# A change to a kernel

A Trainium2 kernel in raw Bass. Each change is traced through the code before it is run; then its result is given, and at the end why.

## The inputs

From the reference program:

~~~python
kernel_name = 'mk_sandwich_d1_jaxref_r8_2b6a85'
~~~

The reference program's inputs, by name, type and shape:

~~~text
L0_attn_hidden_states: float32 [2, 512, 256]
L0_attn_attention_mask: int32 [2, 512]
L0_attn_ln_g: float32 [256]
L0_attn_ln_b: float32 [256]
L0_attn_Wq: float32 [256, 256]
L0_attn_bq: float32 [256]
L0_attn_Wqa: float32 [256, 256]
L0_attn_bqa: float32 [256]
L0_attn_Wk: float32 [256, 256]
L0_attn_bk: float32 [256]
L0_attn_Wka: float32 [256, 256]
L0_attn_bka: float32 [256]
L0_attn_Wv: float32 [256, 256]
L0_attn_bv: float32 [256]
L0_ffn_Wr: float32 [16, 256]
L0_ffn_bias: float32 [16]
L0_ffn_Wg: float32 [16, 256, 128]
L0_ffn_Wu: float32 [16, 256, 128]
L0_ffn_Wd: float32 [16, 128, 256]
L0_ffn_sWg: float32 [256, 128]
L0_ffn_sWu: float32 [256, 128]
L0_ffn_sWd: float32 [128, 256]
~~~

## The kernel

This version passes the check below. Parts that the changes do not touch are left out, as marked.

~~~python
from contextlib import ExitStack
import concourse.bass as bass
from concourse import mybir
F32 = mybir.dt.float32
F32R = mybir.dt.float32r
BF16 = mybir.dt.bfloat16
I32 = mybir.dt.int32
U32 = mybir.dt.uint32
ALU = mybir.AluOpType
ACT = mybir.ActivationFunctionType
AX_X = mybir.AxisListType.X
P = 128
LN_EPS = 1e-5
TOPK_EPS = 1e-9
def block_kernel(nc, x, attn_w, misc, expert_w, out):
    B, S, D = x.shape
    T = B * S
    C = D // P
    NJ = T // P
    JB = S // P
    _, NX, EW = expert_w.shape
    E = NX - 1
    GU = 2 * P
    NCOL = 7
# ... lines 25 to 44 stand in the diff
        def sem(name):
# ... lines 46 to 57 stand in the diff
        col = sb("col", [P, NCOL * C + C * E + 1])
        bias_s = sb("bias_s", [P, 2, C])
        w_stage = sb("w_stage", [P, 2, EW])
        row_halves = rows[:].rearrange("p (b j) d -> p b (j d)", b=B)
        stages = [w_stage[:, 0], w_stage[:, 1], row_halves[:, 0, 0:EW], row_halves[:, 1, 0:EW]]
        w_hi = sb("w_hi", [P, NX, EW], F32R)
        w_lo = sb("w_lo", [P, NX, EW], F32R)
        r_hi = sb("r_hi", [P, C, E], F32R)
        r_lo = sb("r_lo", [P, C, E], F32R)
        xh = sb("xh", [P, RING, 2, C, P], F32R)
# ... lines 68 to 91 stand in the diff
        router = p_feat[:].rearrange("p c t -> p (c t)")
        rt = router[:, 0:12 * NJ * E].rearrange("p (n j e) -> p n j e", j=NJ, e=E)
# ... lines 94 to 107 stand in the diff
        WQ, WQA, WK, WKA, WV = range(5)
# ... lines 109 to 120 stand in the diff
        qa_psum, e_ready, sum_ready, log_ready, inv_ready = (sem(n) for n in ("qa_psum", "e_ready", "sum_ready", "log_ready", "inv_ready"))
        eq_ready, k_psum, mix_ready, v_psum, a_ready = (sem(n) for n in ("eq_ready", "k_psum", "mix_ready", "v_psum", "a_ready"))
        ka_psum = sem("ka_psum")
        w_hi_act = sem("w_hi_act")
        r_split, logits_t_psum, logits_t_ready = sem("r_split"), sem("logits_t_psum"), sem("logits_t_ready")
        w_lo_pool, w_lo_dve = sem("w_lo_pool"), sem("w_lo_dve")
        bias_ready = sem("bias_ready")
# ... lines 128 to 143 stand in the diff
        N_DVE = sum(who == DVE for _, who in plan)
        def expert_at(n):
            return (n - 1) % NX
        def fills(n):
            return sum(plan[m][0] == plan[n][0] for m in range(n + 1))
        def taken_by(who):
            return [n for n in range(NX) if plan[n][1] == who]
        def wait_stage_free(engine, n):
            last = [m for m in range(n) if plan[m][0] == plan[n][0]]
            if last:
                who = plan[last[-1]][1]
                engine.wait_ge(w_lo_dve if who == DVE else w_lo_pool, taken_by(who).index(last[-1]) + 1)
        def tok_tiles(dram, j0, n):
            return dram.rearrange("(j p) d -> p j d", p=P)[:, j0:j0 + n, :]
        x_rows = x.rearrange("b s d -> (b s) d")
        out_rows = out.rearrange("b s d -> (b s) d")
        ATT_BANKS = [(0, 1), (2, 3), (4, 5), (6, 7)]
# ... lines 161 to 168 left out
            for p in after:
                body(p)
        FIRST = SP_PAIRS
        STEPS_BEFORE = range(FIRST - 1, FIRST + 6)
        STEPS_AFTER = range(PAIRS - 2, PAIRS + 2)
# ... lines 174 to 184 stand in the diff
            JH = JB // 2
            def load_x(h):
                sp.dma_start(x_tok[:, h * JH:(h + 1) * JH], tok_tiles(x_rows, h * JH, JH)).then_inc(x_in[h], 16)
            load_x(0)
            load_x(1)
            sp.dma_start(col[:], misc).then_inc(col_in, 16)
            sp.dma_start(w_attn[:, 0:1], attn_w[:, 0:1]).then_inc(wq_in, 16)
            for h in range(2, 2 * B):
                load_x(h)
            sp.dma_start(w_attn[:, 1:3], attn_w[:, 1:3]).then_inc(wqk_in, 16)
            for n in range(NX):
                stage = plan[n][0]
                if stage >= 2 and fills(n) == 1:
                    sp.wait_ge(hT_psum, (stage - 1) * C)
                wait_stage_free(sp, n)
# ... lines 200 to 234 stand in the diff
                return bank[ATT_BANKS[pair][c]]
            def transposed(pair, b):
                for j in range(JB):
                    pe.wait_ge(hat_ready, b * JB + j + 1)
                    for c in range(C):
                        last = pe.transpose(att_bank(pair, c)[:, j * P:(j + 1) * P],
                                            rows[:, b * JB + j, c * P:(c + 1) * P], ident[:])
                        if j == JB - 1:
                            last.then_inc(hT_psum, 1)
            def project(w, src, ready, pair, b, done):
                for ic in range(C):
                    pe.wait_ge(ready, b * C + ic + 1)
                    for oc in range(C):
                        last = pe.matmul(att_bank(pair, oc)[:], w_attn[:, w, ic, oc * P:(oc + 1) * P],
                                         src[:, ic, b * S:(b + 1) * S], start=ic == 0, stop=ic == C - 1)
                        if ic == C - 1:
                            last.then_inc(done, 1)
            def keep_warm(n):
                for _ in range(n):
                    pe.matmul(bank[7][:], ones_bf[:], warm_rows, start=True, stop=True)
            pe.wait_ge(consts2, 2)
# ... lines 256 to 274 left out
            pe.wait_ge(e_ready, U)
# ... lines 276 to 278 left out
            def att_transposed(b, pair):
                pe.wait_ge(a_ready, (b + 1) * C)
                pe.wait_ge(e_ready, U + (b + 1) * C)
                for j in range(JB):
                    for c in range(C):
                        last = pe.transpose(bank[ATT_BANKS[pair][j // 2]][:, (j % 2) * D + c * P:(j % 2) * D + (c + 1) * P],
                                            e_feat[:, c, b * S + j * P:b * S + (j + 1) * P], ident[:])
                    if j % 2:
                        last.then_inc(aT_psum, 1)
            att_transposed(0, 0)
            att_transposed(1, 2)
            def tiles(p):
                return range(1) if (p - FIRST) * 2 + 1 == TILES_MAX else range(2)
            def turn(p, i=0):
                u, par = p % RING, p % 2
# ... lines 294 to 300 stand in the diff
                    for c in range(C):
                        src = rows[:, 2 * p + t, c * P:(c + 1) * P] if p < SP_PAIRS else x_tiles[:, u, t, c * P:(c + 1) * P]
                        last = pe.transpose(bank[2 + par][:, (t * C + c) * P:(t * C + c + 1) * P], src, ident[:])
                last.then_inc(t_done, 1)
            def gate_up(p, i=0):
# ... lines 306 to 310 left out
                for t in tiles(p):
                    dst = bank[4 + par][:, t * GU:(t + 1) * GU]
                    parts = [(a, w, c) for c in range(C) for a, w in ((xh, w_hi), (xh, w_lo))] + [(xl, w_hi, c) for c in range(C)]
                    for n, (a, w, c) in enumerate(parts):
                        last = pe.matmul(dst, a[:, u, t, c, :], w[:, bass.ds(experts[t], 1), c * GU:(c + 1) * GU],
                                         start=n == 0, stop=n == len(parts) - 1)
                last.then_inc(gu_done, 1)
            def turn_act(p, i=0):
                par = p % 2
                pe.wait_ge(act_done, i + p + 1)
                if p >= 2:
                    pe.wait_ge(al_done, i + p - 1)
                for t in tiles(p):
                    last = pe.transpose(bank[6 + par][:, t * P:(t + 1) * P], act_t[:, par, t, :], ident[:])
                last.then_inc(a_done, 1)
            def down(p, i=0):
                par = p % 2
                experts = tile_experts(p)
                pe.wait_ge(al_done, i + p + 1)
                if p >= 2:
                    pe.wait_ge(y_done[par], i // 2 + p // 2)
                for t in tiles(p):
                    dst = bank[par][:, t * D:(t + 1) * D]
                    parts = ((ah, w_hi), (ah, w_lo), (al, w_hi))
                    for n, (a, w) in enumerate(parts):
                        last = pe.matmul(dst, a[:, par, t, :], w[:, bass.ds(experts[t], 1), C * GU:C * GU + D],
                                         start=n == 0, stop=n == len(parts) - 1)
                last.then_inc(d_done, 1)
# ... lines 339 to 346 left out
            def logits(b):
                pe.wait_ge(lo_done, 2 * b + 2)
                parts = [(a, w, c) for c in range(C) for a, w in ((xh, r_hi), (xh, r_lo), (xl, r_hi))]
                for n, (a, w, c) in enumerate(parts):
                    last = pe.matmul(bank[6 + b][0:E, :], w[:, c, :], a[:, 2 * b:2 * b + 2, :, c, :].rearrange("e p t s -> e (p t) s"),
                                     start=n == 0, stop=n == len(parts) - 1)
                last.then_inc(logits_t_psum, 1)
            def logits_by_token(b):
                pe.wait_ge(logits_t_ready, b + 1)
                for j in range(b * JB, (b + 1) * JB):
                    last = pe.transpose(bank[0][:, j * E:(j + 1) * E], logits_t[:, j * P:(j + 1) * P], ident[0:E, 0:E])
                last.then_inc(logits_psum, 1)
            pe.wait_ge(r_split, 2)
            pe.wait_ge(x1_ready, JB)
# ... lines 361 to 370 left out
            pe.wait_ge(x1_ready, 2 * JB)
            pe.wait_ge(w_lo_pool, 1)
# ... lines 373 to 376 left out
            pe.matmul(bank[1][:, 0:NJ * E], earlier[:], flat, start=True, stop=False, skip_group_check=True)
            for j in range(1, NJ):
                last = pe.matmul(bank[1][:, j * E:NJ * E], ones_bf[:], flat[:, 0:(NJ - j) * E], start=False, stop=j == NJ - 1,
                                 skip_group_check=True)
            last.then_inc(rank_psum, 1)
# ... lines 382 to 389 stand in the diff
            gate_up(3)
            turn_act(2)
            down(1)
            turn_act(3)
            down(2)
# ... lines 395 to 403 stand in the diff
            def step(p, i=0):
                if FIRST <= p < PAIRS:
# ... lines 406 to 417 stand in the diff
            act.preload_act_table_set("natural_log_exp_and_others")
            def roots(n):
                act.wait_ge(var_ready, n)
                i, a = norm_order[n - 1]
                act.activation(ln_t[:, i, 1, a], ln_t[:, i, 0, a], ACT.Ln).then_inc(root_ln, 1)
                act.wait_ge(root_ln, n)
                act.activation(ln_t[:, i, 2, a], ln_t[:, i, 1, a], ACT.Exp, scale=-0.5).then_inc(root_ready, 1)
            def attention_norm(n, b):
                i, a = norm_order[n - 1]
                act.wait_ge(shift_ready, n - 2)
                for j in range(a.start, a.stop):
                    rows_psum = bank[ATT_BANKS[2 * b][(j % JB) // 2]][:, (j % 2) * D:(j % 2 + 1) * D]
                    act.activation(rows[:, j, 0:D], rows_psum, ACT.Identity, bias=ln_t[:, i, 6, j:j + 1],
                                   scale=ln_t[:, i, 5, j:j + 1]).then_inc(att_ready, 1)
            def normalise(n):
                i, a = norm_order[n - 1]
                act.wait_ge(shift_ready, n - 2)
                for j in range(a.start, a.stop):
                    act.activation(rows[:, j, 0:D], x_tok[:, j], ACT.Identity, bias=ln_t[:, i, 6, j:j + 1],
                                   scale=ln_t[:, i, 5, j:j + 1]).then_inc(xn_ready, 1)
# ... lines 438 to 474 left out
            def hi(p, i=0):
                u, par = p % RING, p % 2
                act.wait_ge(t_done, i + p + 1)
                if p >= RING:
                    act.wait_ge(gu_done, i + p - RING + 1)
                act.activation(xh[:, u].rearrange("p t c s -> p (t c s)"), bank[2 + par][:], ACT.Copy).then_inc(hi_done, 1)
            def silu(p, i=0):
                par = p % 2
                act.wait_ge(gu_done, i + p + 1)
                if p >= 2:
                    act.wait_ge(act_done, i + p - 1)
                act.activation(silu_t[:, par], bank[4 + par][:].rearrange("p (t g) -> p t g", t=2)[:, :, 0:P],
                               ACT.Silu).then_inc(silu_done, 1)
            def act_hi(p, i=0):
                par = p % 2
                act.wait_ge(a_done, i + p + 1)
                if p >= 2:
                    act.wait_ge(d_done, i + p - 1)
                act.activation(ah[:, par].rearrange("p t s -> p (t s)"), bank[6 + par][:, 0:2 * P], ACT.Copy).then_inc(ah_done, 1)
            def y_odd(p, i=0):
                if p % 2 == 0:
                    return
                u = p % RING
                act.wait_ge(d_done, i + p + 1)
                if p < SP_PAIRS:
# ... lines 500 to 506 stand in the diff
            affine(0)
            roots(2)
            split_hi(0, 2)
            query(0)
            affine(1)
# ... lines 512 to 530 left out
            act.wait_ge(w_lo_pool, NX - N_DVE)
            act.wait_ge(w_lo_dve, N_DVE)
# ... lines 533 to 541 left out
            hi(2)
            hi(3)
            logits_bias(0)
            logits_bias(1)
# ... lines 546 to 551 stand in the diff
            silu(2)
            act_hi(1)
            silu(3)
            act_hi(2)
            y_odd(1)
            act_hi(3)
# ... lines 558 to 590 stand in the diff
            def chain(ins):
                steps[0] += 1
                ins.then_inc(v_chain, 1)
                v.wait_ge(v_chain, steps[0])
            def statistics(n, srcs, scale, eps, ready=()):
                i, a = norm_order[n - 1]
                for t, src in enumerate(srcs):
                    if ready:
                        v.wait_ge(*ready[t])
                    last = v.bn_stats(stats[:, a.start + t, :], src)
                chain(last)
                finish_statistics(n, scale, eps)
            def finish_statistics(n, scale, eps):
                i, a = norm_order[n - 1]
                for j in range(a.start, a.stop):
                    last = v.bn_aggr(mv[:, i, j, :], stats[:, j, :])
                chain(last)
                v.tensor_scalar(ln_t[:, i, 0, a], mv[:, i, a, 1], scale, eps, ALU.mult, ALU.add).then_inc(var_ready, 1)
            def refine(n, want_shift=False):
                i, a = norm_order[n - 1]
                v.wait_ge(root_ready, n)
                chain(v.tensor_tensor(ln_t[:, i, 3, a], ln_t[:, i, 2, a], ln_t[:, i, 2, a], ALU.mult))
                chain(v.scalar_tensor_tensor(ln_t[:, i, 4, a], ln_t[:, i, 3, a], -0.5, ln_t[:, i, 0, a], ALU.mult, ALU.mult))
                chain(v.scalar_tensor_tensor(ln_t[:, i, 5, a], ln_t[:, i, 4, a], 1.5, ln_t[:, i, 2, a], ALU.add, ALU.mult))
                if want_shift:
                    v.scalar_tensor_tensor(ln_t[:, i, 6, a], mv[:, i, a, 0], -1.0, ln_t[:, i, 5, a], ALU.mult, ALU.mult).then_inc(shift_ready, 1)
# ... lines 617 to 644 left out
            def pool_query(b, pair):
                a = slice(b * S, (b + 1) * S)
                for c in range(C):
# ... lines 648 to 653 left out
                    v.scalar_tensor_tensor(m_feat[:, c, a], bank[ATT_BANKS[pair][c]][:], bk[:, c:c + 1], p_feat[:, c, a],
                                           ALU.add, ALU.mult).then_inc(mix_ready, 1)
            def pool_keys(b):
                a = slice(b * S, (b + 1) * S)
                for c in range(C):
                    n = b * C + c
                    v.wait_ge(inv_ready, U + n + 1)
                    v.wait_ge(eq_ready, U + n + 1)
                    chain(v.tensor_tensor(s_feat[:, c, a], m_feat[:, c, a], s_feat[:, c, a], ALU.mult))
                    chain(v.tensor_tensor_scan(p_feat[:, c, a], s_feat[:, c, a], s_feat[:, c, a], 0.0, ALU.add, ALU.bypass))
            def values(b, pair):
                a = slice(b * S, (b + 1) * S)
                for c in range(C):
                    v.wait_ge(v_psum, b * C + c + 1)
                    v.scalar_tensor_tensor(e_feat[:, c, a], bank[ATT_BANKS[pair][c]][:], bv[:, c:c + 1], p_feat[:, c, a],
                                           ALU.add, ALU.mult).then_inc(a_ready, 1)
            def att_rows(b, j):
                return bank[ATT_BANKS[2 * b][j // 2]][:, (j % 2) * D:(j % 2 + 1) * D]
            def att_statistics(n, b):
                v.wait_ge(aT_psum, 2 * b + 2)
                statistics(n, [att_rows(b, j) for j in range(JB)], 1.0, LN_EPS)
            def ffn_statistics(n, b):
                v.wait_ge(x1_ready, (b + 1) * JB)
                statistics(n, [x_tok[:, b * JB + j] for j in range(JB)], 1.0, LN_EPS)
# ... lines 678 to 686 stand in the diff
                par = p % 2
                v.wait_ge(silu_done, i + p + 1)
                if p >= 2:
                    v.wait_ge(a_done, i + p - 1)
                v.tensor_tensor(act_t[:, par], silu_t[:, par], bank[4 + par][:].rearrange("p (t g) -> p t g", t=2)[:, :, P:GU],
                                ALU.mult).then_inc(act_done, 1)
            def act_lo(p, i=0):
                par = p % 2
                v.wait_ge(ah_done, i + p + 1)
                v.tensor_tensor(al[:, par].rearrange("p t s -> p (t s)"), bank[6 + par][:, 0:2 * P],
                                ah[:, par].rearrange("p t s -> p (t s)").bitcast(F32), ALU.subtract).then_inc(al_done, 1)
            def y_even(p, i=0):
                if p % 2:
                    return
                u = p % RING
                v.wait_ge(d_done, i + p + 1)
                if p < SP_PAIRS:
# ... lines 704 to 710 stand in the diff
            pool_query(0, 1)
            split(3, 4)
            cumulate(0, 1)
            pool_query(1, 3)
# ... lines 715 to 735 left out
            v.wait_ge(logits_psum, B)
# ... lines 737 to 748 left out
            v.tensor_tensor(chosen[:], chosen_k[:, 0], chosen_k[:, 1], ALU.add).then_inc(chosen_ready, 1)
            v.tensor_tensor(rt[:, 1], logits, over_e(rs[:, 0]), ALU.subtract).then_inc(logits_ready, 1)
            v.tensor_tensor(rs[:, 6], rs[:, 3], rs[:, 0], ALU.subtract).then_inc(logits_ready, 1)
            chain(v.memset(before[:, 0:1], 0.0))
            v.wait_ge(rank_psum, 2)
            chain(v.tensor_scalar(ex[:, 0], bank[7][:, 256:256 + E], 1.0 / P, 0.5 - 0.5 / P, ALU.mult, ALU.add))
            chain(v.tensor_scalar(ex[:, 1], ex[:, 0], ROUND, -ROUND, ALU.add, ALU.add))
            chain(v.tensor_tensor_scan(before[:, 1:], ex[:, 1], ex[:, 1], 0.0, ALU.add, ALU.bypass))
            chain(v.scalar_tensor_tensor(rt[:, 10], over_j(before[:, 0:E]), float(P),
# ... lines 758 to 764 stand in the diff
            v.tensor_scalar(tile_e_i[:], tile_e[0:1, 0], float(E - 1), None, ALU.min).then_inc(tile_e_ready, 1)
            v.wait_ge(exp_ready, 2)
            chain(v.tensor_reduce(rs[:, 5], rt[:, 2], AX_X, ALU.add))
            chain(v.scalar_tensor_tensor(rs[:, 6], rs[:, 5], TOPK_EPS, rs[:, 4], ALU.mult, ALU.add))
# ... lines 769 to 776 stand in the diff
            y_even(0)
            gated(3)
            act_lo(2)
            act_lo(3)
# ... lines 781 to 821 stand in the diff
            g.affine_select(out=ident[:], in_=ident[:], compare_op=ALU.not_equal, fill=1.0, base=0,
# ... lines 823 to 834 stand in the diff
                for i, n in list(enumerate(pool_experts))[first:last]:
                    e = expert_at(n)
                    g.wait_ge(w_hi_act, i + 1)
                    g.tensor_tensor(w_lo[:, e], stages[plan[n][0]], w_hi[:, e].bitcast(F32), ALU.subtract).then_inc(w_lo_pool, 1)
            def weighted(which, b):
                src = m_feat if which else q_feat
                for c in range(C):
                    a = slice(b * S, (b + 1) * S)
                    g.wait_ge(e_ready, which * U + b * C + c + 1)
# ... lines 844 to 847 left out
                    g.tensor_tensor(src[:, c, a], e_feat[:, c, a], src[:, c, a], ALU.mult).then_inc(eq_ready, 1)
# ... lines 849 to 853 left out
            weighted(1, 0)
            split_lo(8, 9)
            weighted(1, 1)
            split_lo(9, NX)
# ... lines 858 to 899 stand in the diff
    from concourse.bass_utils import run_bass_kernel_spmd
    a = {n: np.asarray(v) for n, v in inputs.items()}
    x = np.ascontiguousarray(a["L0_attn_hidden_states"])
    D = x.shape[2]
    C = D // P
# ... lines 905 to 908 left out
    E = wr.shape[2]
# ... lines 910 to 926 left out
~~~

## The check

Each version is built for the chip and then run in the instruction-level simulator with its race detector on. The run must end, and the outputs must be finite and agree with the reference within bounds. A version can fail by a data race, a semaphore race, a deadlock, NaN or inf, wrong values, a read of memory that it has not written, or a refusal by the build. The simulator fills memory that was never written with NaN and refuses most reads of bytes that still belong to an earlier tile. The race detector takes semaphore waits and drains, with what follows from them, as order. Queue order serves between TensorE's matmuls and transposes, except in the row-tile case below; on another engine it does not order a compute instruction's write after an earlier compute instruction's read, whatever the distance. It also counts as data races, when nothing orders them, two engines on one PSUM bank and 32-partition quadrant, reads included; two matmuls from different row tiles of one tiling mode into one bank and quadrant; and two Pool instructions in which different Q7 cores both read or both write the same 16 partitions, the cores being counted from each operand's start partition. A wait on an engine's compute instruction covers its earlier compute instructions. Most reads of SBUF or PSUM bytes last written under another tensor's name are refused, padding included.

## Change 1, to the kernel above

~~~diff
--- before.py
+++ after.py
@@ -25,20 +25,17 @@
     K = 2
     TILES_MAX = (K * T) // P + E - 1
     TILES = TILES_MAX + TILES_MAX % 2
-    ROW = D + 1
     SP_PAIRS = NJ // 2
     PAIRS = SP_PAIRS + TILES // 2
     RING = 4
     U = B * C
     SCALE = 1.0 / float(D) ** 0.5
     WARM_START, WARM_FIRST, WARM_ROUTER, WARM_UP = 20, 5, 7, 9
-    OUT_GROUPS = 4
-    OG = NJ // OUT_GROUPS
+    OUT_GROUPS = [slice(j, j + 2) for j in range(0, NJ - 2, 2)] + [slice(NJ - 2, NJ - 1), slice(NJ - 1, NJ)]
     ROUND = 1.5 * 2.0 ** 23
-    NO_ROW = 1 << 20
     assert (TILES % 2, NJ % 2, (PAIRS - SP_PAIRS) % RING, SP_PAIRS % RING) == (0, 0, 0, 0)
-    slots = nc.dram_tensor("slots", (TILES * P, ROW), F32).ap()
-    routed = nc.dram_tensor("routed", (K * T, D), F32).ap()
+    normed = nc.dram_tensor("normed", (T, D), F32).ap()
+    y_slots = nc.dram_tensor("y_slots", (TILES * P, D), F32).ap()
     with ExitStack() as ctx:
         def sb(name, shape, dt=F32):
             return ctx.enter_context(nc.sbuf_tensor(name, shape, dt))
@@ -46,12 +43,11 @@
             return ctx.enter_context(nc.semaphore(name))
         bank = [ctx.enter_context(nc.psum_tensor(f"bank{i}", [P, 512], F32)) for i in range(8)]
         x_tok = sb("x_tok", [P, NJ, D])
-        rows = sb("rows", [P, NJ, ROW])
+        rows = sb("rows", [P, NJ, D])
         h_feat = sb("h_feat", [P, C, T])
         q_feat = sb("q_feat", [P, C, T])
         e_feat = sb("e_feat", [P, C, T])
-        s_mem = sb("s_mem", [P, RING * 2 * ROW])
-        s_feat = s_mem[:, 0:C * T].rearrange("p (c t) -> p c t", c=C)
+        s_feat = sb("s_feat", [P, C, T])
         p_feat = sb("p_feat", [P, C, T])
         m_feat = sb("m_feat", [P, C, T])
         w_attn = sb("w_attn", [P, 5, C, D])
@@ -68,24 +64,25 @@
         xl = sb("xl", [P, RING, 2, C, P], F32R)
         ah = sb("ah", [P, 2, 2, P], F32R)
         al = sb("al", [P, 2, 2, P], F32R)
-        x_tiles = s_mem[:].rearrange("p (r t d) -> p r t d", r=RING, t=2)
+        x_tiles = s_feat[:].rearrange("p c (r d) -> p (c r) d", d=2 * D).rearrange("p r (t d) -> p r t d", t=2)
         y_tiles = p_feat[:].rearrange("p c (r d) -> p (c r) d", d=2 * D).rearrange("p r (t d) -> p r t d", t=2)
         y_shared = q_feat[:].rearrange("p c (j d) -> p (c j) d", d=D)
         y_choice = [h_feat[:].rearrange("p c (j d) -> p (c j) d", d=D),
                     m_feat[:].rearrange("p c (j d) -> p (c j) d", d=D)]
         act_t = w_attn[:, 0].rearrange("p c (t i) -> p c t i", t=2)
         silu_t = w_attn[:, 1].rearrange("p c (t i) -> p c t i", t=2)
-        total = s_feat.rearrange("p c (j d) -> p (c j) d", d=D)
+        total = s_feat[:].rearrange("p c (j d) -> p (c j) d", d=D)
         result = e_feat[:].rearrange("p c (j d) -> p (c j) d", d=D)
         logits_t = m_feat[0:E, 0]
-        pad_row = sb("pad_row", [P, ROW])
         ident = sb("ident", [P, P])
         earlier = sb("earlier", [P, P], BF16)
         ones_bf = sb("ones_bf", [P, P], BF16)
-        idx_i = sb("idx_i", [P, E + TILES], I32)
-        idx_f = sb("idx_f", [P, E + TILES])
-        rev_e, tile_no = idx_f[:, 0:E], idx_f[:, E:]
-        row_no = sb("row_no", [P, K, NJ], I32)
+        N_IDX = E + TILES + P + K * NJ + 1
+        idx_i = sb("idx_i", [P, N_IDX], I32)
+        idx_f = sb("idx_f", [P, N_IDX])
+        rev_e, tile_no, pos_no = idx_f[:, 0:E], idx_f[:, E:E + TILES], idx_f[:, E + TILES:E + TILES + P]
+        tok_hi = idx_f[:, E + TILES + P:N_IDX - 1]
+        tok_lo = idx_f[:, N_IDX - 1:]
         stats = sb("stats", [P, NJ, 6])
         mv = sb("mv", [P, 4, NJ, 2])
         ln_t = sb("ln_t", [P, 4, 7, NJ])
@@ -94,14 +91,21 @@
         cmp = router[:, 12 * NJ * E:].rearrange("p (m e) -> p m e", e=E)
         chosen = sb("chosen", [P, NJ, E], BF16)
         warm_rows = ones_bf[:].rearrange("p (o i) -> p o i", o=1).to_broadcast([P, 4, P])
-        rs = w_attn[:, 2, 1, 0:10 * NJ].rearrange("p (n j) -> p n j", j=NJ)
-        ex = w_attn[:, 2, 1, 10 * NJ:10 * NJ + 4 * E].rearrange("p (n e) -> p n e", e=E)
+        rs = w_attn[:, 2, 1, 0:16 * NJ].rearrange("p (n j) -> p n j", j=NJ)
+        ex = w_attn[:, 2, 1, 16 * NJ:16 * NJ + 4 * E].rearrange("p (n e) -> p n e", e=E)
         before = w_attn[:, 2, 0, 4 * TILES:4 * TILES + E + 1]
         tile_e = w_attn[:, 2, 0, 0:4 * TILES].rearrange("p (n m) -> p n m", m=TILES)
         tile_e_i = sb("tile_e_i", [1, TILES], I32)
         slot_of = sb("slot_of", [P, K, NJ], U32)
         gate_w = sb("gate_w", [P, K, NJ])
-        slot_row = sb("slot_row", [P, TILES], U32)
+        token_of = sb("token_of", [P, TILES], U32)
+        KJ = K * NJ
+        one_hots = w_stage[:].rearrange("p s n -> p (s n)").bitcast(BF16)
+        pos_hot = one_hots[:, 0:KJ * P].rearrange("p (n s) -> p n s", s=P)
+        tile_lo = one_hots[:, KJ * P:KJ * (P + TILES)].rearrange("p (n m) -> p n m", m=TILES)
+        tile_hi = one_hots[:, KJ * (P + TILES):KJ * (P + 2 * TILES)].rearrange("p (n m) -> p n m", m=TILES)
+        tile_hot = e_feat[:, 0, 0:KJ * TILES].rearrange("p (n m) -> p n m", m=TILES)
+        assert KJ * (P + 2 * TILES) <= 4 * EW
         g_col, b_col, bq, bqa, bk, bka, bv = [col[:, i * C:(i + 1) * C] for i in range(NCOL)]
         wr = col[:, NCOL * C:NCOL * C + C * E].rearrange("p (c e) -> p c e", c=C)
         r_bias = col[0:E, NCOL * C + C * E:]
@@ -109,12 +113,12 @@
         x_in = [sem(f"x_in{h}") for h in range(2 * B)]
         col_in, wq_in, wqk_in, wrest_in = sem("col_in"), sem("wq_in"), sem("wqk_in"), sem("wrest_in")
         stage_in = [sem(f"stage_in{i}") for i in range(4)]
-        pad_made, pad_out = sem("pad_made"), sem("pad_out")
-        consts, consts2, row_nos = sem("consts"), sem("consts2"), sem("row_nos")
+        consts, consts2 = sem("consts"), sem("consts2")
         v_chain = sem("v_chain")
         var_ready, root_ln, root_ready = (sem(n) for n in ("var_ready", "root_ln", "root_ready"))
         shift_ready, out_normed = sem("shift_ready"), sem("out_normed")
-        total_ready, last_normed = sem("total_ready"), sem("last_normed")
+        first_added = sem("first_added")
+        total_ready = sem("total_ready")
         hat_ready = sem("hat_ready")
         hT_psum, hT_ready = sem("hT_psum"), sem("hT_ready")
         q_psum, q_ready = sem("q_psum"), sem("q_ready")
@@ -128,16 +132,16 @@
         aT_psum, att_ready, x1_ready, xn_ready = sem("aT_psum"), sem("att_ready"), sem("x1_ready"), sem("xn_ready")
         logits_psum, logits_ready, exp_ready = sem("logits_psum"), sem("logits_ready"), sem("exp_ready")
         chosen_ready, rank_psum, slot_ready, tile_e_ready = (sem(n) for n in ("chosen_ready", "rank_psum", "slot_ready", "tile_e_ready"))
-        rows_out = [[sem(f"rows_out{k}{b}") for b in range(B)] for k in range(K)]
-        id_ready, row_nos_kept, gates_ready = sem("id_ready"), sem("row_nos_kept"), sem("gates_ready")
+        gates_ready, normed_out = sem("gates_ready"), sem("normed_out")
+        tile_hot_ready, pos_hot_ready, tile_lo_ready, tile_hi_ready, token_psum, token_ready = (
+            sem(n) for n in ("tile_hot_ready", "pos_hot_ready", "tile_lo_ready", "tile_hi_ready", "token_psum", "token_ready"))
         xt_in = [sem(f"xt_in{u}") for u in range(RING)]
         t_done, hi_done, lo_done, gu_done, silu_done, act_done = (sem(n) for n in ("t_done", "hi_done", "lo_done", "gu_done", "silu_done", "act_done"))
         a_done, ah_done, al_done, d_done = (sem(n) for n in ("a_done", "ah_done", "al_done", "d_done"))
         y_done = [sem("y_done_even"), sem("y_done_odd")]
         y_out = [sem(f"y_out{u}") for u in range(RING)]
-        yc_in = [sem(f"yc_in{o}") for o in range(OUT_GROUPS)]
-        first_weighted, first_and_shared = sem("first_weighted"), sem("first_and_shared")
-        o_ready, o_out = [sem(f"o_ready{o}") for o in range(OUT_GROUPS)], sem("o_out")
+        yc_in = [[sem(f"yc_in{k}_{j}") for j in range(NJ)] for k in range(K)]
+        o_ready, o_out = [sem(f"o_ready{o}") for o in range(len(OUT_GROUPS))], sem("o_out")
         DVE, POOL = "dve", "pool"
         plan = [(0, POOL), (1, POOL), (2, DVE), (0, DVE), (1, DVE), (2, POOL), (3, POOL), (0, POOL), (1, DVE),
                 (2, POOL), (3, POOL), (0, POOL), (1, DVE), (2, POOL), (3, POOL), (0, POOL), (1, POOL)]
@@ -174,11 +178,7 @@
         N_IN, N_ATT, N_FFN, N_OUT = range(4)
         norm_order = [(i, slice(b * JB, (b + 1) * JB)) for i, b in
                       ((N_IN, 0), (N_IN, 1), (N_ATT, 0), (N_ATT, 1), (N_FFN, 0), (N_FFN, 1))]
-        norm_order += [(N_OUT, slice(b * JB, (b + 1) * JB)) for b in range(B)]
-        def add_x1(engine, tiles):
-            for j in tiles:
-                engine.wait_ge(out_normed, j + 1)
-                engine.tensor_tensor(result[:, j], total[:, j], x_tok[:, j], ALU.add).then_inc(o_ready[j // OG], 1)
+        norm_order += [(N_OUT, a) for a in OUT_GROUPS]
         block = ctx.enter_context(nc.Block())
         @block.sync
         def _(sp):
@@ -200,35 +200,20 @@
                 sp.dma_start(stages[stage], expert_w[:, expert_at(n)]).then_inc(stage_in[stage], 16)
                 if n == 3:
                     sp.dma_start(w_attn[:, 3:5], attn_w[:, 3:5]).then_inc(wrest_in, 16)
-            sp.wait_ge(pad_made, 2)
-            sp.dma_start(slots.rearrange("(m p) d -> p m d", p=P),
-                         pad_row[:].rearrange("p (o d) -> p o d", o=1).to_broadcast([P, TILES, ROW])
-                         ).then_inc(pad_out, 16)
-            for k in range(K):
-                for b in range(B):
-                    sp.wait_ge(rows_out[k][b], 16 * JB)
-            def load(p, i=0):
-                u = p % RING
-                if not (isinstance(i, int) and p < FIRST + RING):
-                    sp.wait_ge(row_nos_kept, i + p - RING - FIRST + 1)
-                sp.dma_start(x_tiles[:, u],
-                             slots.rearrange("(m t p) d -> m p t d", p=P, t=2)[bass.ds(i + p - FIRST, 1)]
-                             .rearrange("o p t d -> (o p) t d")).then_inc(xt_in[u], 16)
-            sp.wait_ge(inv_ready, 2 * U)
-            for p in range(FIRST, FIRST + RING):
-                load(p)
-            with sp.Fori(0, (PAIRS - FIRST) // RING - 1, 1) as i:
+            for b in range(B):
+                sp.wait_ge(xn_ready, (b + 1) * JB)
+                sp.dma_start(tok_tiles(normed, b * JB, JB), rows[:, b * JB:(b + 1) * JB]).then_inc(normed_out, 16)
+            def store(p, i=0):
+                sp.wait_ge(y_done[p % 2], i // 2 + p // 2 + 1)
+                sp.dma_start(y_slots.rearrange("(m t p) d -> m p t d", p=P, t=2)[bass.ds(i + p - FIRST, 1)]
+                             .rearrange("o p t d -> (o p) t d"), y_tiles[:, p % RING]).then_inc(y_out[p % RING], 16)
+            with sp.Fori(0, (PAIRS - FIRST) // RING, 1) as i:
                 for u in range(RING):
-                    load(FIRST + RING + u, i * RING)
-            for u in range(RING):
-                sp.wait_ge(y_out[u], 16 * sum(m // 2 % RING == u for m in range(TILES_MAX)))
-            for o in range(OUT_GROUPS):
-                for k in range(K):
-                    sp.dma_start(y_choice[k][:, o * OG:(o + 1) * OG], tok_tiles(routed, k * NJ + o * OG, OG)).then_inc(yc_in[o], 16)
-            for o in range(OUT_GROUPS):
-                sp.wait_ge(o_ready[o], OG)
-                sp.dma_start(tok_tiles(out_rows, o * OG, OG), result[:, o * OG:(o + 1) * OG]).then_inc(o_out, 16)
-            sp.wait_ge(o_out, 16 * OUT_GROUPS)
+                    store(FIRST + u, i * RING)
+            for o, a in enumerate(OUT_GROUPS):
+                sp.wait_ge(o_ready[o], a.stop - a.start)
+                sp.dma_start(tok_tiles(out_rows, a.start, a.stop - a.start), result[:, a]).then_inc(o_out, 16)
+            sp.wait_ge(o_out, 16 * len(OUT_GROUPS))
         @block.tensor
         def _(pe):
             def att_bank(pair, c):
@@ -294,7 +279,7 @@
                 if p < SP_PAIRS:
                     pe.wait_ge(xn_ready, 2 * p + 2)
                 else:
-                    pe.wait_ge(xt_in[u], 16 * ((p - FIRST) // RING + 1) + (i * (16 // RING)))
+                    pe.wait_ge(xt_in[u], 32 * ((p - FIRST) // RING + 1) + i * (32 // RING))
                 if p >= 2:
                     pe.wait_ge(lo_done, i + p - 1)
                 for t in tiles(p):
@@ -382,8 +367,17 @@
             for j in range(NJ):
                 last = pe.matmul(bank[7][:, 256:256 + E], ones_bf[:], chosen[:, j, :], start=j == 0, stop=j == NJ - 1)
             last.then_inc(rank_psum, 1)
+            pe.wait_ge(tile_lo_ready, 1)
+            pe.wait_ge(tile_hi_ready, 1)
+            for n in range(KJ):
+                pe.wait_ge(pos_hot_ready, n + 1)
+                for m, part in enumerate((tile_lo, tile_hi)):
+                    last = pe.matmul(bank[1][:, 256:256 + TILES], pos_hot[:, n], part[:, n], start=n + m == 0,
+                                     stop=n == KJ - 1 and m == 1)
+            last.then_inc(token_psum, 1)
             turn_act(0)
             gate_up(2)
+            pe.wait_ge(token_ready, 1)
             pe.wait_ge(slot_ready, 1)
             turn_act(1)
             down(0)
@@ -395,9 +389,6 @@
             down(3)
             pe.wait_ge(tile_e_ready, 1)
             load_experts(FIRST)
-            pe.wait_ge(al_done, SP_PAIRS)
-            pe.wait_ge(rows_out[K - 1][B - 1], 16 * JB)
-            keep_warm(WARM_UP)
             pe.wait_ge(w_lo_dve, N_DVE)
             pe.wait_ge(w_lo_pool, NX - N_DVE)
             turn(FIRST)
@@ -406,12 +397,12 @@
                     gate_up(p, i)
                 if FIRST <= p + 1 < PAIRS and p >= FIRST:
                     load_experts(p + 1, i)
+                if FIRST <= p - 2 < PAIRS:
+                    down(p - 2, i)
+                if FIRST <= p - 1 < PAIRS:
+                    turn_act(p - 1, i)
                 if p + 2 < PAIRS or not isinstance(i, int):
                     turn(p + 2, i)
-                if FIRST <= p - 1 < PAIRS:
-                    turn_act(p - 1, i)
-                if FIRST <= p - 2 < PAIRS:
-                    down(p - 2, i)
             routed_steps(pe, STEPS_BEFORE, step, STEPS_AFTER)
         @block.scalar
         def _(act):
@@ -500,7 +491,7 @@
                     act.activation(y_shared[:, 2 * p:2 * p + 2].rearrange("p t d -> p (t d)"), bank[1][:], ACT.Copy).then_inc(y_done[1], 1)
                     return
                 if p >= FIRST + RING:
-                    act.wait_ge(y_out[u], 32 * ((p - FIRST) // RING) + i * (32 // RING))
+                    act.wait_ge(y_out[u], 16 * ((p - FIRST) // RING) + i * (16 // RING))
                 act.activation(y_tiles[:, u].rearrange("p t d -> p (t d)"), bank[1][:], ACT.Copy).then_inc(y_done[1], 1)
             act.wait_ge(col_in, 16)
             roots(1)
@@ -546,6 +537,8 @@
             act.wait_ge(logits_ready, 2)
             act.activation(rt[:, 2], rt[:, 1], ACT.Exp).then_inc(exp_ready, 1)
             act.activation(rs[:, 4], rs[:, 6], ACT.Exp).then_inc(exp_ready, 1)
+            act.wait_ge(tile_hot_ready, 1)
+            act.activation(tile_lo, tile_hot, ACT.Copy, scale=tok_lo).then_inc(tile_lo_ready, 1)
             silu(0)
             silu(1)
             act_hi(0)
@@ -558,33 +551,23 @@
             y_odd(3)
             hi(FIRST)
             def step(p, i=0):
+                if FIRST <= p < PAIRS:
+                    silu(p, i)
+                if FIRST <= p - 2 < PAIRS:
+                    y_odd(p - 2, i)
+                if FIRST <= p - 1 < PAIRS:
+                    act_hi(p - 1, i)
                 if p + 2 < PAIRS or not isinstance(i, int):
                     hi(p + 2, i)
-                if FIRST <= p < PAIRS:
-                    silu(p, i)
-                if FIRST <= p - 1 < PAIRS:
-                    act_hi(p - 1, i)
-                if FIRST <= p - 2 < PAIRS:
-                    y_odd(p - 2, i)
             routed_steps(act, STEPS_BEFORE, step, STEPS_AFTER)
             act.preload_act_table_set("natural_log_exp_and_others")
-            act.wait_ge(gates_ready, 1)
-            def first_choices(o):
-                act.wait_ge(yc_in[o], 16 * K)
-                for j in range(o * OG, (o + 1) * OG):
-                    act.activation(y_choice[0][:, j], y_choice[0][:, j], ACT.Copy, scale=gate_w[:, 0, j:j + 1]
-                                   ).then_inc(first_weighted, 1)
-            def output_norm(b):
-                i, a = norm_order[6 + b]
-                act.wait_ge(shift_ready, 5 + b)
-                for j in range(a.start, min(a.stop, NJ - 1)):
+            for o in range(len(OUT_GROUPS)):
+                i, a = norm_order[6 + o]
+                roots(7 + o)
+                act.wait_ge(shift_ready, 5 + o)
+                for j in range(a.start, a.stop):
                     act.activation(total[:, j], total[:, j], ACT.Identity, bias=ln_t[:, i, 6, j:j + 1],
                                    scale=ln_t[:, i, 5, j:j + 1]).then_inc(out_normed, 1)
-            for o in range(OUT_GROUPS):
-                first_choices(o)
-            for b in range(B):
-                roots(7 + b)
-                output_norm(b)
         @block.vector
         def _(v):
             steps = [0]
@@ -678,9 +661,6 @@
             def lo(p, i=0):
                 u, par = p % RING, p % 2
                 v.wait_ge(hi_done, i + p + 1)
-                if p >= FIRST:
-                    v.tensor_copy(slot_row[:, bass.ds((i + (p - FIRST)) * 2, 2)], x_tiles[:, u, :, D].bitcast(U32)
-                                  ).then_inc(row_nos_kept, 1)
                 v.tensor_tensor(xl[:, u].rearrange("p t c s -> p (t c s)"), bank[2 + par][:],
                                 xh[:, u].rearrange("p t c s -> p (t c s)").bitcast(F32), ALU.subtract).then_inc(lo_done, 1)
             def gated(p, i=0):
@@ -704,7 +684,7 @@
                     v.tensor_copy(y_shared[:, 2 * p:2 * p + 2].rearrange("p t d -> p (t d)"), bank[0][:]).then_inc(y_done[0], 1)
                     return
                 if p >= FIRST + RING:
-                    v.wait_ge(y_out[u], 32 * ((p - FIRST) // RING) + i * (32 // RING))
+                    v.wait_ge(y_out[u], 16 * ((p - FIRST) // RING) + i * (16 // RING))
                 v.tensor_copy(y_tiles[:, u].rearrange("p t d -> p (t d)"), bank[0][:]).then_inc(y_done[0], 1)
             split(0, 3)
             cumulate(0, 0)
@@ -758,7 +738,21 @@
                                          bank[1][:, 0:NJ * E].rearrange("p (j e) -> p j e", e=E), ALU.mult, ALU.add))
             chain(v.tensor_tensor(rt[:, 6:8], chosen_k, rt[:, 10:11].to_broadcast([P, K, NJ, E]), ALU.mult))
             chain(v.tensor_reduce(rs[:, 8:10], rt[:, 6:8], AX_X, ALU.add))
-            v.tensor_copy(slot_of[:], rs[:, 8:10]).then_inc(slot_ready, 1)
+            slot, tile_f, pos = (rs[:, n:n + 2].rearrange("p k j -> p (k j)") for n in (8, 12, 14))
+            chain(v.tensor_scalar(rs[:, 10:12].rearrange("p k j -> p (k j)"), slot, 1.0 / P, 0.5 / P - 0.5, ALU.mult, ALU.add))
+            chain(v.tensor_scalar(tile_f, rs[:, 10:12].rearrange("p k j -> p (k j)"), ROUND, -ROUND, ALU.add, ALU.add))
+            v.tensor_tensor(tile_hot, tile_f.rearrange("p (n o) -> p n o", o=1).to_broadcast([P, KJ, TILES]),
+                            tile_no.rearrange("p (o m) -> p o m", o=1).to_broadcast([P, KJ, TILES]), ALU.is_equal
+                            ).then_inc(tile_hot_ready, 1)
+            chain(v.scalar_tensor_tensor(pos, tile_f, -float(P), slot, ALU.mult, ALU.add))
+            v.wait_ge(w_lo_pool, NX - N_DVE)
+            for n in range(KJ):
+                v.tensor_scalar(pos_hot[:, n], pos_no, pos[:, n:n + 1], None, ALU.is_equal).then_inc(pos_hot_ready, 1)
+            v.tensor_copy(slot_of[:].rearrange("p k j -> p (k j)"), slot).then_inc(slot_ready, 1)
+            gated(0)
+            v.wait_ge(token_psum, 1)
+            v.tensor_copy(token_of[:], bank[1][:, 256:256 + TILES]).then_inc(token_ready, 1)
+            gated(1)
             chain(v.tensor_tensor(cmp[:], before[:, 1:].rearrange("p (o e) -> p o e", o=1).to_broadcast([P, TILES, E]),
                                   tile_no.rearrange("p (m o) -> p m o", o=1).to_broadcast([P, TILES, E]), ALU.is_le))
             chain(v.tensor_reduce(tile_e[:, 0], cmp[:], AX_X, ALU.add))
@@ -769,8 +763,6 @@
             chain(v.tensor_scalar(rs[:, 7], rs[:, 6], 1.0, None, ALU.add))
             chain(v.reciprocal(gate_w[:, 0], rs[:, 7]))
             v.tensor_tensor(gate_w[:, 1], gate_w[:, 0], rs[:, 4], ALU.mult).then_inc(gates_ready, 1)
-            gated(0)
-            gated(1)
             act_lo(0)
             gated(2)
             act_lo(1)
@@ -781,41 +773,37 @@
             y_even(2)
             lo(FIRST)
             def step(p, i=0):
+                if FIRST <= p < PAIRS:
+                    gated(p, i)
+                if FIRST <= p - 2 < PAIRS:
+                    y_even(p - 2, i)
+                if FIRST <= p - 1 < PAIRS:
+                    act_lo(p - 1, i)
                 if p + 2 < PAIRS or not isinstance(i, int):
                     lo(p + 2, i)
-                if FIRST <= p < PAIRS:
-                    gated(p, i)
-                if FIRST <= p - 1 < PAIRS:
-                    act_lo(p - 1, i)
-                if FIRST <= p - 2 < PAIRS:
-                    y_even(p - 2, i)
             routed_steps(v, STEPS_BEFORE, step, STEPS_AFTER)
             v.wait_ge(y_done[1], PAIRS // 2)
-            def experts_sum(j):
-                v.wait_ge(first_and_shared, j + 1)
-                v.scalar_tensor_tensor(total[:, j], y_choice[1][:, j], gate_w[:, 1, j:j + 1], y_choice[0][:, j],
-                                       ALU.mult, ALU.add).then_inc(total_ready, 1)
-            def sum_statistics(j):
-                v.wait_ge(total_ready, j + 1)
-                return v.bn_stats(stats[:, j, :], total[:, j])
-            for b in range(B):
-                experts_sum(b * JB)
-                for j in range(b * JB + 1, (b + 1) * JB):
-                    experts_sum(j)
-                    sum_statistics(j - 1)
-                chain(sum_statistics((b + 1) * JB - 1))
-                finish_statistics(7 + b, 1.0, LN_EPS)
-                refine(7 + b, True)
-            i, a = norm_order[-1]
-            v.tensor_scalar(total[:, NJ - 1], total[:, NJ - 1], mv[:, i, NJ - 1, 0:1], ln_t[:, i, 5, NJ - 1:NJ],
-                            ALU.subtract, ALU.mult).then_inc(last_normed, 1)
-            add_x1(v, range(NJ - JB + 1, NJ - 1))
-            v.wait_ge(last_normed, 1)
-            v.tensor_tensor(result[:, NJ - 1], total[:, NJ - 1], x_tok[:, NJ - 1], ALU.add).then_inc(o_ready[-1], 1)
+            v.wait_ge(gates_ready, 1)
+            for o, a in enumerate(OUT_GROUPS):
+                for j in range(a.start, a.stop):
+                    v.wait_ge(yc_in[0][j], 16)
+                    v.scalar_tensor_tensor(total[:, j], y_choice[0][:, j], gate_w[:, 0, j:j + 1], y_shared[:, j],
+                                           ALU.mult, ALU.add).then_inc(first_added, 1)
+                    v.wait_ge(first_added, j + 1)
+                    v.wait_ge(yc_in[1][j], 16)
+                    v.scalar_tensor_tensor(total[:, j], y_choice[1][:, j], gate_w[:, 1, j:j + 1], total[:, j],
+                                           ALU.mult, ALU.add).then_inc(total_ready, 1)
+                    v.wait_ge(total_ready, j + 1)
+                    last = v.bn_stats(stats[:, j, :], total[:, j])
+                chain(last)
+                finish_statistics(7 + o, 1.0, LN_EPS)
+                refine(7 + o, True)
+                for j in range(a.start, a.stop):
+                    v.wait_ge(out_normed, j + 1)
+                    v.tensor_tensor(result[:, j], total[:, j], x_tok[:, j], ALU.add).then_inc(o_ready[o], 1)
         @block.gpsimd
         def _(g):
             g.memset(ident[:], 0.0).then_inc(consts, 1)
-            g.memset(pad_row[:], 0.0).then_inc(pad_made, 1)
             g.memset(earlier[:], 1.0).then_inc(consts, 1)
             g.memset(ones_bf[:], 1.0).then_inc(consts, 1)
             g.wait_ge(consts, 3)
@@ -823,12 +811,12 @@
                             pattern=[[-1, P]], channel_multiplier=1).then_inc(consts2, 1)
             g.affine_select(out=earlier[:], in_=earlier[:], compare_op=ALU.is_gt, fill=0.0, base=0,
                             pattern=[[1, P]], channel_multiplier=-1).then_inc(consts2, 1)
-            g.wait_ge(pad_made, 1)
-            g.iota(pad_row[:, D:ROW].bitcast(I32), [[1, 1]], base=NO_ROW, channel_multiplier=0).then_inc(pad_made, 1)
             g.iota(idx_i[:, 0:E], [[-1, E]], base=E, channel_multiplier=0).then_inc(consts, 1)
             g.iota(idx_i[:, E:E + TILES], [[1, TILES]], base=0, channel_multiplier=0).then_inc(consts, 1)
-            g.iota(row_no[:], [[T, K], [P, NJ]], base=0, channel_multiplier=1).then_inc(row_nos, 1)
-            g.wait_ge(consts, 5)
+            g.iota(idx_i[:, E + TILES:E + TILES + P], [[1, P]], base=0, channel_multiplier=0).then_inc(consts, 1)
+            g.iota(idx_i[:, E + TILES + P:N_IDX - 1], [[0, K], [P, NJ]], base=0, channel_multiplier=0).then_inc(consts, 1)
+            g.iota(idx_i[:, N_IDX - 1:], [[1, 1]], base=0, channel_multiplier=1).then_inc(consts, 1)
+            g.wait_ge(consts, 8)
             g.tensor_copy(idx_f[:], idx_i[:]).then_inc(consts2, 1)
             pool_experts = taken_by(POOL)
             def split_lo(first, last):
@@ -858,42 +846,29 @@
             for j in range(NJ):
                 g.wait_ge(att_ready, j + 1)
                 g.tensor_tensor(x_tok[:, j], rows[:, j, 0:D], x_tok[:, j], ALU.add).then_inc(x1_ready, 1)
-            g.wait_ge(row_nos, 1)
-            def row_ids(k, b):
-                half = slice(b * JB, (b + 1) * JB)
-                g.tensor_copy(rows[:, half, D].bitcast(I32), row_no[:, k, half]).then_inc(id_ready, 1)
             g.wait_ge(w_lo_pool, NX - N_DVE)
             g.wait_ge(w_lo_dve, N_DVE)
-            for b in range(B):
-                row_ids(0, b)
-            g.wait_ge(pad_out, 16)
+            g.wait_ge(tile_hot_ready, 1)
+            g.tensor_tensor(tile_hi, tile_hot, tok_hi.rearrange("p (n o) -> p n o", o=1).to_broadcast([P, KJ, TILES]),
+                            ALU.mult).then_inc(tile_hi_ready, 1)
+            g.wait_ge(normed_out, 16 * B)
+            g.wait_ge(token_ready, 1)
+            for p in range(FIRST, PAIRS):
+                if p >= FIRST + RING:
+                    g.wait_ge(t_done, p - RING + 1)
+                for t in range(2):
+                    m = (p - FIRST) * 2 + t
+                    g.indirect_dma_start(out=x_tiles[:, p % RING, t], out_offset=None, in_=normed,
+                                         in_offset=bass.IndirectOffsetOnAxis(token_of[:, m:m + 1], 0)
+                                         ).then_inc(xt_in[p % RING], 16)
             g.wait_ge(slot_ready, 1)
-            for k in range(K):
-                for b in range(B):
-                    if k:
-                        g.wait_ge(rows_out[k - 1][b], 16 * JB)
-                        row_ids(k, b)
-                    g.wait_ge(id_ready, k * B + b + 1)
-                    for j in range(b * JB, (b + 1) * JB):
-                        g.indirect_dma_start(out=slots, out_offset=bass.IndirectOffsetOnAxis(slot_of[:, k, j:j + 1], 0),
-                                             in_=rows[:, j, :], in_offset=None).then_inc(rows_out[k][b], 16)
-            for p in range(FIRST, PAIRS):
-                g.wait_ge(row_nos_kept, p - FIRST + 1)
-                g.wait_ge(y_done[p % 2], p // 2 + 1)
-                for t in range(min(2, TILES_MAX - (p - FIRST) * 2)):
-                    m = (p - FIRST) * 2 + t
-                    g.indirect_dma_start(out=routed, out_offset=bass.IndirectOffsetOnAxis(slot_row[:, m:m + 1], 0),
-                                         in_=y_tiles[:, p % RING, t], in_offset=None, bounds_check=K * T - 1,
-                                         oob_is_err=False).then_inc(y_out[p % RING], 16)
-            g.wait_ge(y_done[0], PAIRS // 2)
-            g.wait_ge(y_done[1], PAIRS // 2)
-            def add_shared(o):
-                for j in range(o * OG, (o + 1) * OG):
-                    g.wait_ge(first_weighted, j + 1)
-                    g.tensor_tensor(y_choice[0][:, j], y_choice[0][:, j], y_shared[:, j], ALU.add).then_inc(first_and_shared, 1)
-            for o in range(OUT_GROUPS):
-                add_shared(o)
-            add_x1(g, range(NJ - JB + 1))
+            for u in range(RING):
+                g.wait_ge(y_out[u], 16 * (PAIRS - FIRST) // RING)
+            for j in range(NJ):
+                for k in range(K):
+                    g.indirect_dma_start(out=y_choice[k][:, j], out_offset=None, in_=y_slots,
+                                         in_offset=bass.IndirectOffsetOnAxis(slot_of[:, k, j:j + 1], 0)
+                                         ).then_inc(yc_in[k][j], 16)
 def kernel(**inputs):
     import numpy as np
     import concourse.bacc as bacc
~~~

### Trace

1. Hunks in order.
 - Constants: `ROW` and `NO_ROW` go. `OUT_GROUPS` becomes a list of slices. DRAM `normed` and `y_slots` replace `slots` and `routed`.
 - SBUF: `rows` is D wide, `s_feat` is a full tensor, `x_tiles` views it, `pad_row` goes, `idx_i`/`idx_f` grow.
 - Router: `rs` has 16 rows. `pos_hot`, `tile_lo` and `tile_hi` are bf16 views of `w_stage`, and `tile_hot` lies in `e_feat`.
 - Semaphores: the token set, `normed_out`, `first_added` and `yc_in[k][j]` are new.
 - SP stores `normed`, then y pairs, then outputs.
 - PE: `xt_in` counts by 32, token matmuls go to `bank[1][:, 256:]`, the last warm-up goes, and the step order changes.
 - ACT and DVE: `tile_lo`, the one-hots, early `gated(0)`/`gated(1)`, and a per-group tail.
 - Pool: three more iotas, `tile_hi`, and gathers instead of scatters.

2. Sizes. The bank views imply D=256, C=2 and S=512, so JB=4; the split input loads and bank pairs fit B=2, NJ=8, T=1024. The 17-entry plan gives E=16. TILES_MAX=31, TILES=32, SP_PAIRS=4, PAIRS=20, KJ=16. EW is C*GU+D=768. The assert reads 16*(128+64)=3072 <= 4*768=3072, exactly equal. `w_stage` holds 1536 fp32, or 3072 bf16. `rs` plus `ex` need 128+64=192 of 256 columns.

3. SBUF space. In bytes per partition: x_tok and rows 16384, six feature tensors 49152, w_attn 10240, w_stage 6144, w_hi/w_lo 104448, xh/xl 16384, ah/al 4096, together 206848. The small tensors add about 5012, giving about 211860 against about 212,800. The change itself is idx +1160, pad_row -1028, rows -32, s_mem -32, row_no -64: +4 bytes. It fits.

4. Stages in `rows`. `row_halves[:, b, 0:EW]` now covers 768 of 1024 elements, j=0..2 exactly; the 257 stride also touched only j=0..2. No new overlap.

5. Can the one-hots overwrite a live weight stage? ACT has `wait_ge(w_lo_pool, NX - N_DVE)` and `wait_ge(w_lo_dve, N_DVE)` earlier on its queue; Pool has both before `tile_hi`. DVE waits `w_lo_pool` before `pos_hot`. The last fills of stages 0 and 1 are plan 15 and 16, both POOL, and the DVE-consumed fills came before them. Closed by those waits.

6. `tile_hot` in `e_feat`. Previous readers on the other engines are PE's attention transposes, covered by `v.wait_ge(aT_psum, 2 * b + 2)`, and Pool's `weighted`, covered by `eq_ready`. `result` overwrites it much later; the ACT and Pool reads reach DVE through `tile_lo_ready`/`tile_hi_ready`, PE and `token_psum`.

7. Index arithmetic. Slot 128m+r gives m + r/128 + 0.0039 - 0.5, within 0.497 of m, so rounding gives m. pos = slot-128m. `tok_hi` is j*128, at most 896=7*128, exact in bf16; `tok_lo` is 0..127, exact. Each occupied slot sums one low and one high part in fp32. Padding slots give token 0, a valid row. `consts` counts 3+5=8, matching `wait_ge(consts, 8)`. The new iota pattern has 2*8 elements for 16 columns.

8. Bank 1. Does the token group's start harm the rank result? The rank group is finished, and DVE reads columns 0:128 in a chained instruction before producing `tile_hot_ready`. `start` clears bits, not data, as the Trainium skill's PSUM page states, and this is the sole open group. PE waits `token_ready` before `down(1)`, which closes the overwrite of columns 256:288.

9. Is there a cycle around token building? DVE sends tile_hot, pos_hot 1..16 and slot_ready, then `gated(0)` needs silu(0). ACT does `tile_lo` then silu(0), which needs only gu_done 1; the placement of gate_up(0)/(1) is in lines left out. PE does the token matmuls, then `turn_act(0)` with act_done 1. DVE then copies tokens and PE continues; `turn_act(1)` gets act_done 2 from `gated(1)`. No loop appears.

10. The removed `sp.wait_ge(inv_ready, 2 * U)` guarded `s_feat`. DVE's `pool_keys` waits `inv_ready` up to 2U and chains its reads; `tile_hot_ready` and `token_ready` follow, and Pool waits both before gathering. The removed `al_done` wait served the warm-up on bank 7, also removed; `turn_act(5)` still waits al_done 4.

11. Gathers. p=4..7 need no slot wait; p=8 waits t_done 5, which is turn(4); p=19 waits 16, turn(15). Each pair adds 2*16=32. PE at p=4 waits 32, p=12 in the loop waits 96, p=19 waits 128. Slot reuse follows the PE wait, so increments cannot mix. `normed_out` at 32 precedes every gather, and `xn_ready` 4 and 8 precede the two stores. Rows are not rewritten afterwards.

12. Step order, step 10: PE does gate_up(10), down(8), turn_act(9), turn(12). down(8) needs al_done 9, from DVE's step 9; turn_act(9) needs gated(9). ACT's y_odd and act_hi, and DVE's y_even and act_lo, follow the same order. The first steps, p=3..5, skip down; the last, 21, runs down(19). No cycle.

13. Stores. p=4 waits y_done[0] of 3 (p=0,2,4); p=19 waits y_done[1] of 10. Reuse at p=8 waits y_out 16, at p=16 waits 48. Pool waits 16*16//4=64. Tile 31 is a stale but written half bank, stored and never selected.

14. Tail. OUT_GROUPS is 0:2, 2:4, 4:6, 6:7, 7:8. n=7+o, shift wait 5+o: four earlier shifts, then one each. `total` is waited through `first_added` and `total_ready`; bn_stats is chained before ACT's in-place norm; `out_normed` precedes the add. o_ready is 2,2,2,1,1 as SP waits. The gather into spare x_tiles[3,1] was covered by PE's 128, so `total` may overwrite it. DVE-written `y_shared` rows are ordered through SP's y_done[0], y_out, Pool and `yc_in`.

15. Weighing. No printed line leads to a failure. The riskiest access is the gather into `s_feat` after the removed `inv_ready` wait, closed by `g.wait_ge(token_ready, 1)` behind DVE's own `inv_ready` waits. The narrow SBUF margin, the iota shape and the unseen lines leave some doubt. The forecast is a pass.

Verdict before the run: it passes the check (chance of passing: 83 in 100).

### Result

The version passed the check.

## Why change 1 passed

A near version deadlocked:

~~~text
DeadlockException: Deadlock detected!
simulate(): machine quiescent with 6 timeline(s) still parked — deadlock:
  The program has branches, so an instruction said to be still to come may never run.
  Core 0: PE is stuck at I-1456 (EventSemaphore, just before kernel.py:288): xt_in3 (Sem167) is 112 and must be >= 128. Everything found on this core that adds to it has run; PL I-2851 (DMACopy, kernel.py:862) is the last in program order.
[cut]
~~~

From that version to this one:

~~~diff
--- before.py
+++ after.py
@@ -280,5 +280,5 @@
                     pe.wait_ge(xn_ready, 2 * p + 2)
                 else:
-                    pe.wait_ge(xt_in[u], 32 * ((p - FIRST) // RING) + 16 * len(tiles(p)) + i * (32 // RING))
+                    pe.wait_ge(xt_in[u], 32 * ((p - FIRST) // RING + 1) + i * (32 // RING))
                 if p >= 2:
                     pe.wait_ge(lo_done, i + p - 1)
@@ -859,8 +859,7 @@
                 for t in range(2):
                     m = (p - FIRST) * 2 + t
-                    if m < TILES_MAX:
-                        g.indirect_dma_start(out=x_tiles[:, p % RING, t], out_offset=None, in_=normed,
-                                             in_offset=bass.IndirectOffsetOnAxis(token_of[:, m:m + 1], 0)
-                                             ).then_inc(xt_in[p % RING], 16)
+                    g.indirect_dma_start(out=x_tiles[:, p % RING, t], out_offset=None, in_=normed,
+                                         in_offset=bass.IndirectOffsetOnAxis(token_of[:, m:m + 1], 0)
+                                         ).then_inc(xt_in[p % RING], 16)
             g.wait_ge(slot_ready, 1)
             for u in range(RING):
~~~

The count on `xt_in[u]` could most easily have broken at the last pair. `TILES_MAX` is 31 and `TILES` is 32, so pair 19 has tile 30 and the spare tile 31. `STEPS_BEFORE` ends at step 9 and `STEPS_AFTER` begins at 18, so steps 10 to 17 run in the loop. They include `turn(19)`, which is emitted as a smaller Python `p` plus a runtime `i`.

In the near version PE waited for `16 * len(tiles(p))`, and `tiles` tests only the Python `p`. For `turn(15)` with `i` = 4 that gives 64 + 32 + 32 = 128. Pool skipped tile 31 through `if m < TILES_MAX`, so slot 3 received 32 for each of pairs 7, 11 and 15 and 16 for pair 19: 112. The message shows exactly these values, 112 against 128, with every adder already run. The loop body is left out; the message confirms the split.

The passing version gathers both tiles of every pair, so slot 3 reaches 4 * 32 = 128, the value of `32 * ((p - FIRST) // RING + 1) + i * (32 // RING)`. Tile 31 holds no slot, so its `token_of` is 0, a valid row of `normed`, and both transposes read landed data. The rule comes from the code and the message: a wait needs that many increments.

The trace in hindsight. The forecast was right. Step 11 decided it: each pair adds 2*16 = 32, and the waits for pairs 4, 12 and 19 are 32, 96 and 128, all of which recount. Step 7 covers the spare tile's token 0, and step 14 the spare gather. The SBUF sum of 211860 bytes against about 212,800 also recounts. Step 11 did not say why the last pair needs the full 128: `tiles` cannot see `i`. Step 9 left the place of `gate_up(0)` and `gate_up(1)` to lines left out, and step 5 relied on the printed lines only. The pass settles, for the simulator, the doubts about the SBUF margin, the iota shape and the unseen lines; a chip was not run.

To carry over. When a producer unrolled in Python feeds a consumer inside a runtime loop, compute the last trip's wait from the Python argument plus `i`, and compare it with the increments really issued, above all where the last item is partial.
